# A change to a kernel

A Trainium2 kernel in raw Bass for eight cores. Each change is traced through the code before it is run; then its result is given, and at the end why.

## The inputs

From the reference program:

~~~python
kernel_name = 'mk_prb_d1_jaxref_1024_ab427d'
def setup_inputs(seed: int = 0):
    np.random.seed(seed)
    _w = jnp.asarray
    def _L0_attn_setup():
        import jax, jax.numpy as jnp
        import numpy as np
        import math
        D_MODEL = 1024
        EMB = 1024
        key = jax.random.key(seed)
        ks = jax.random.split(key, 9)
        s = 1.0 / math.sqrt(EMB)
        x = jax.random.normal(ks[0], (4, 2048, EMB), dtype=jnp.float32)
        W1 = jax.random.uniform(ks[1], (EMB, EMB), minval=-s, maxval=s)
        b1 = jax.random.uniform(ks[2], (EMB,), minval=-s, maxval=s)
        W2 = jax.random.uniform(ks[3], (EMB, EMB), minval=-s, maxval=s)
        b2 = jax.random.uniform(ks[4], (EMB,), minval=-s, maxval=s)
        W3 = jax.random.uniform(ks[5], (EMB, EMB), minval=-s, maxval=s)
        b3 = jax.random.uniform(ks[6], (EMB,), minval=-s, maxval=s)
        W4 = jax.random.uniform(ks[7], (EMB, EMB), minval=-s, maxval=s)
        b4 = jax.random.uniform(ks[8], (EMB,), minval=-s, maxval=s)
        return {'x': x, 'W1': W1, 'b1': b1, 'W2': W2, 'b2': b2, 'W3': W3, 'b3': b3, 'W4': W4, 'b4': b4}
    _L0_attn_in = _L0_attn_setup()
    def _L0_ffn_setup():
        import jax, jax.numpy as jnp
        import numpy as np
        OUT_FEATURES = 512
        IN_FEATURES = 512
        def _unfold_tt(G1, G2):
            W = jnp.einsum('abcd,cefg->abefdg', G1, G2)
            return W.reshape(OUT_FEATURES, IN_FEATURES)
        key = jax.random.key(seed)
        ks = jax.random.split(key, 5)
        std = np.sqrt(2.0 / IN_FEATURES).astype(np.float32)
        x = jax.random.normal(ks[0], (8, 4096, 2 * IN_FEATURES), dtype=jnp.float32)
        G1_R = jax.random.uniform(ks[1], (1, 32, 4, 32), jnp.float32, -std, std)
        G2_R = jax.random.uniform(ks[2], (4, 16, 1, 16), jnp.float32, -std, std)
        G1_I = jax.random.uniform(ks[3], (1, 32, 4, 32), jnp.float32, -std, std)
        G2_I = jax.random.uniform(ks[4], (4, 16, 1, 16), jnp.float32, -std, std)
        bias_real = jnp.zeros((OUT_FEATURES,), jnp.float32)
        bias_imag = jnp.zeros((OUT_FEATURES,), jnp.float32)
        return {'x': x, 'G1_R': G1_R, 'G2_R': G2_R, 'G1_I': G1_I, 'G2_I': G2_I, 'bias_real': bias_real, 'bias_imag': bias_imag}
    _L0_ffn_in = _L0_ffn_setup()
    _d = {
        "L0_attn_x": _L0_attn_in["x"],
        "L0_attn_W1": _L0_attn_in["W1"],
        "L0_attn_b1": _L0_attn_in["b1"],
        "L0_attn_W2": _L0_attn_in["W2"],
        "L0_attn_b2": _L0_attn_in["b2"],
        "L0_attn_W3": _L0_attn_in["W3"],
        "L0_attn_b3": _L0_attn_in["b3"],
        "L0_attn_W4": _L0_attn_in["W4"],
        "L0_attn_b4": _L0_attn_in["b4"],
        "L0_ffn_G1_R": _L0_ffn_in["G1_R"],
        "L0_ffn_G2_R": _L0_ffn_in["G2_R"],
        "L0_ffn_G1_I": _L0_ffn_in["G1_I"],
        "L0_ffn_G2_I": _L0_ffn_in["G2_I"],
        "L0_ffn_bias_real": _L0_ffn_in["bias_real"],
        "L0_ffn_bias_imag": _L0_ffn_in["bias_imag"],
    }
    _x0 = _d["L0_attn_x"]
    _d["L0_attn_x"] = jax.random.normal(jax.random.fold_in(jax.random.key(seed), 1), (8, 4096, 1024), dtype=_x0.dtype)
    del _x0
    return _d
~~~

## The kernel

This version passes the check below.

~~~python
import numpy as np
import concourse.bass as bass
import concourse.mybir as mybir
from concourse.bass_utils import run_bass_kernel_spmd
from contextlib import ExitStack
F32 = mybir.dt.float32
BF16 = mybir.dt.bfloat16
AF = mybir.ActivationFunctionType
ALU = mybir.AluOpType
AX = mybir.AxisListType
D = 1024
NCORES = 8
SCALE = 0.03125
T = 4096
NT = T // 128
NTB = T // 512
NGRP = NT // 4
AFOLD = 13
NPE = 8
def build_nc():
    nc = bass.Bass("TRN2", target_bir_lowering=False,
                   dynamic_dma_scratch_size=8192)
    x_d = nc.dram_tensor("x", [T, D], F32, kind="ExternalInput").ap()
    w1_d = nc.dram_tensor("W1", [D, D], F32, kind="ExternalInput").ap()
    b1_d = nc.dram_tensor("b1", [D], F32, kind="ExternalInput").ap()
    w2_d = nc.dram_tensor("W2", [D, D], F32, kind="ExternalInput").ap()
    b2_d = nc.dram_tensor("b2", [D], F32, kind="ExternalInput").ap()
    w3_d = nc.dram_tensor("W3", [D, D], F32, kind="ExternalInput").ap()
    b3_d = nc.dram_tensor("b3", [D], F32, kind="ExternalInput").ap()
    w4_d = nc.dram_tensor("W4", [D, D], F32, kind="ExternalInput").ap()
    b4_d = nc.dram_tensor("b4", [D], F32, kind="ExternalInput").ap()
    g1r_d = nc.dram_tensor("G1R", [1, 32, 4, 32], F32, kind="ExternalInput").ap()
    g2r_d = nc.dram_tensor("G2R", [4, 16, 1, 16], F32, kind="ExternalInput").ap()
    g1i_d = nc.dram_tensor("G1I", [1, 32, 4, 32], F32, kind="ExternalInput").ap()
    g2i_d = nc.dram_tensor("G2I", [4, 16, 1, 16], F32, kind="ExternalInput").ap()
    br_d = nc.dram_tensor("brl", [512], F32, kind="ExternalInput").ap()
    bi_d = nc.dram_tensor("bim", [512], F32, kind="ExternalInput").ap()
    out_d = nc.dram_tensor("out", [T, D], F32, kind="ExternalOutput").ap()
    es = ExitStack()
    E = es.enter_context
    XT = E(nc.sbuf_tensor("XT", [128, 8, T], BF16))
    V = E(nc.sbuf_tensor("V", [128, NT, D], BF16))
    A = E(nc.sbuf_tensor("A", [128, 8, D], BF16))
    Wf = E(nc.sbuf_tensor("Wf", [128, 4, 1536], BF16))
    S = E(nc.sbuf_tensor("S", [128, 2048], F32))
    Et = E(nc.sbuf_tensor("Et", [128, 4096], BF16))
    ET = E(nc.sbuf_tensor("ET", [128, 2, 32, 128], BF16))
    GT = E(nc.sbuf_tensor("GT", [128, 8, 512], BF16))
    xr = E(nc.sbuf_tensor("xr", [128, 2, D], F32))
    cb = E(nc.sbuf_tensor("cb", [128, D], F32))
    ub = E(nc.sbuf_tensor("ub", [128, D], F32))
    XS = E(nc.sbuf_tensor("XS", [128, 4, 128], BF16))
    junk = E(nc.sbuf_tensor("junk", [128, D], BF16))
    b1c = E(nc.sbuf_tensor("b1c", [128, 8], BF16))
    cc = E(nc.sbuf_tensor("cc", [128, 9], F32))
    su = E(nc.sbuf_tensor("su", [128, 1], F32))
    nsc = E(nc.sbuf_tensor("nsc", [128, 1], F32))
    rstd = E(nc.sbuf_tensor("rstd", [128, NT], F32))
    nmr = E(nc.sbuf_tensor("nmr", [128, NT], F32))
    c2 = E(nc.sbuf_tensor("c2", [128, NT], F32))
    mx8 = E(nc.sbuf_tensor("mx8", [128, 8], F32))
    mxv = E(nc.sbuf_tensor("mxv", [128, 1], F32))
    mxr = E(nc.sbuf_tensor("mxr", [128, 1], F32))
    rraw = E(nc.sbuf_tensor("rraw", [128, 1], F32))
    rrow = E(nc.sbuf_tensor("rrow", [128, 1], F32))
    ngm = E(nc.sbuf_tensor("ngm", [128, 1], F32))
    r8 = E(nc.sbuf_tensor("r8", [128, 2, 2], F32))
    rsm = E(nc.sbuf_tensor("rsm", [128, 1], F32))
    rrv = E(nc.sbuf_tensor("rrv", [128, 1], F32))
    xg = [S[:, 0:1024], S[:, 1024:2048], xr[:, 0, :], Et[:, 2048:4096].bitcast(F32)]
    b4_in = xr[:, 1, :]
    bias_in = xr[:, 1, :]
    W3raw = V[:, 8:16, :]
    W4raw = V[:, 16:24, :]
    W2raw = V[:, 24:32, :]
    W2T = XT[:, :, 3072:4096]
    W1raw = A
    W1T = V[:, 24:32, :]
    W3T = XT[:, :, 3072:4096]
    W4half = [W4raw[:, :, 0:512], W4raw[:, :, 512:1024]]
    W34 = ET[:, :, :, :].rearrange("p a b c -> p (a b c)").rearrange("p (k n) -> p k n", k=8)
    ident = XS[:, 0, :]
    bn6 = XS[:, 1, 0:96].bitcast(F32).rearrange("p (s n) -> p s n", s=4)
    bn2 = XS[:, 1, 96:112].bitcast(F32).rearrange("p (s n) -> p s n", s=4)
    vep = XS[:, 1, 112:120].bitcast(F32).unsqueeze(2)
    sd1 = XS[:, 1, 120:128].bitcast(F32).unsqueeze(2)
    xnn = [Et[:, 0:1024], Et[:, 1024:2048]]
    aflat = A[:, :, :].rearrange("p a n -> p (a n)").bitcast(F32)
    g1e = [aflat[:, 512 * ri:512 * (ri + 1)].rearrange("p (q d g) -> p q d g", q=4, d=8)
           for ri in range(2)]
    g2e = [aflat[0:64, 1024 + 128 * ri:1152 + 128 * ri].rearrange("p (d g) -> p d g", d=8)
           for ri in range(2)]
    g1x = [Wf[:, :, 1024 + 256 * ri:1280 + 256 * ri].bitcast(F32)
           .rearrange("p q (b c) -> p q b c", b=32) for ri in range(2)]
    g2x = [junk[:, 128 * ri:128 * (ri + 1)].bitcast(F32).rearrange("p (c e) -> p c e", c=4)
           for ri in range(2)]
    identF = aflat[:, 2432:2560]
    g1n = [aflat[:, 2560 + 32 * ri:2592 + 32 * ri] for ri in range(2)]
    g2n = [aflat[0:64, 2624 + 16 * ri:2640 + 16 * ri] for ri in range(2)]
    bn8 = aflat[0:24, 2656:2784]
    gtf = GT[:, :, :].rearrange("p a n -> p (a n)").bitcast(F32)
    wacc, wtmp = [gtf[:, 1024 * v:1024 * (v + 1)]
                  .rearrange("p (q b e) -> p q b e", q=2, b=32) for v in range(2)]
    rep = ub[:, :].bitcast(BF16).rearrange("p (s j n) -> p s j n", s=2, j=8)
    b2rep = rep[:, 0]
    b3rep = rep[:, 1]
    ring = E(nc.psum_tensor("ring", [128, 2048], F32))
    po = E(nc.psum_tensor("po", [128, 1024], F32))
    pf = E(nc.psum_tensor("pf", [128, 1024], F32))
    bank = [ring[:, 512 * b:512 * (b + 1)] for b in range(4)]
    pt = [bank[b].bitcast(BF16).rearrange("p (j n) -> p j n", j=8) for b in range(2)]
    big = [po, pf]
    obank = [po[:, 0:512], po[:, 512:1024], pf[:, 0:512], pf[:, 512:1024]]
    fold = ([(m, 0) for m in range(4)] + [(8, 0)] + [(m, 0) for m in range(4, 8)]
            + [(8, 1)] + [(m, 1) for m in range(8)])
    last = [pf[:, 0:512], po[:, 512:1024]]
    gps = [bank[2], bank[3]]
    g2ps = [bank[2][:, 0:64], bank[2][:, 64:128]]
    bps = bank[2][:, 128:152]
    def sem(name):
        return E(nc.semaphore(name))
    s_gtp, s_w3tp, s_w34m = sem("gtp"), sem("w3tp"), sem("w34m")
    s_xtp, s_vmm, s_w2tp = sem("xtp"), sem("vmm"), sem("w2tp")
    s_cm, s_am, s_ubm = sem("cm"), sem("am"), sem("ubm")
    s_gmm, s_smm, s_pv, s_pvl = sem("gmm"), sem("smm"), sem("pv"), sem("pvl")
    s_k1, s_k2, s_k3 = sem("k1"), sem("k2"), sem("k3")
    s_pt = [sem("pt0"), sem("pt1")]
    s_idf, s_g1e, s_rep, s_cbe = sem("idf"), sem("g1e"), sem("rep"), sem("cbe")
    s_wdv = sem("wdv")
    s_bns, s_bna, s_vep, s_nmr = sem("bns"), sem("bna"), sem("vep"), sem("nmr")
    s_c, s_ub, s_su, s_c2 = sem("c"), sem("ub"), sem("su"), sem("c2")
    s_smx, s_mxc, s_rraw, s_rrow = sem("smx"), sem("mxc"), sem("rraw"), sem("rrow")
    s_mxr, s_ngm, s_rs = sem("mxr"), sem("ngm"), sem("rs")
    s_add1, s_add2, s_add3 = sem("add1"), sem("add2"), sem("add3")
    s_rr, s_cmb = sem("rr"), sem("cmb")
    s_g2e, s_g1x, s_g2x = sem("g2e"), sem("g1x"), sem("g2x")
    s_ln, s_rstd, s_w34e = sem("ln"), sem("rstd"), sem("w34e")
    s_vev, s_ae, s_gev, s_scp, s_exp = sem("vev"), sem("ae"), sem("gev"), sem("scp"), sem("exp")
    s_id, s_nsc, s_lnap, s_wsum, s_cba = sem("id"), sem("nsc"), sem("lnap"), sem("wsum"), sem("cba")
    s_xs = sem("xs")
    d_g1 = [sem("d_g1r"), sem("d_g1i")]
    d_g2, d_bb, d_bc = sem("d_g2"), sem("d_bb"), sem("d_bc")
    d_w1t = [sem(f"d_w1t{k}") for k in range(4)]
    d_w2 = [sem(f"d_w2{k}") for k in range(4)]
    d_w1 = [sem(f"d_w1{k}") for k in range(4)]
    d_w4a = [sem(f"d_w4a{k}") for k in range(4)]
    d_w4b = sem("d_w4b")
    d_w3 = [sem(f"d_w3{k}") for k in range(8)]
    d_xg = [sem(f"d_xg{k}") for k in range(4)]
    d_xt = [sem("d_xt0"), sem("d_xt1")]
    d_xr = [sem("d_xr0"), sem("d_xr1")]
    d_t = [sem("d_t0"), sem("d_t1")]
    d_out = [sem("d_out0"), sem("d_out1")]
    def step_groups(k):
        w2 = [("w2", k - 1)] if 1 <= k < 9 else []
        return ([("xn", k + 2)] if k + 2 < NPE else []) + w2
    groups = ([("w3", m) for m in range(8)] + [("xn", 0), ("xn", 1)]
              + [g for k in range(NT) for g in step_groups(k)])
    seq = {g: q for q, g in enumerate(groups)}
    def turned(k):
        if k < NPE:
            q = seq["xn", k]
            return s_pt[q % 2], q // 2 + 1
        return d_xt[k % 2], 16 * ((k - NPE) // 2 + 1)
    def rows(k):
        return slice(k * 128, (k + 1) * 128)
    def sync_program(e):
        for ri, g1 in enumerate((g1r_d, g1i_d)):
            e.dma_start(g1n[ri], bass.AP(g1.tensor, 0, [[32, 128], [1, 32]])
                        ).then_inc(d_g1[ri], 16)
        e.wait_ge(d_w4b, 16)
        for k in range(4):
            e.dma_start(xg[k], x_d[rows(k), :]).then_inc(d_xg[k], 16)
        for k in range(NT):
            e.wait_ge(s_lnap, k + 1)
            if k >= NPE:
                if k == 24:
                    e.wait_ge(s_am, 16)
                e.dma_start_transpose(XT[:, :, rows(k)], xnn[k % 2]).then_inc(d_xt[k % 2], 16)
            if k + 4 < NT:
                e.dma_start(xg[k % 4], x_d[rows(k + 4), :]).then_inc(d_xg[k % 4], 16)
            if k in (11, 13, 15, 17):
                p = (k - 11) // 2
                if p == 0:
                    e.wait_ge(s_w2tp, 8)
                e.wait_ge(d_w1[p], 16)
                for m in (2 * p, 2 * p + 1):
                    e.dma_start_transpose(W1T[:, :, rows(m)], W1raw[:, m, :]
                                          ).then_inc(d_w1t[p], 16)
            if k == 22:
                e.dma_start(b4_in, bass.AP(b4_d.tensor, 0, [[0, 128], [1, 1024]])
                            ).then_inc(d_bb, 16)
            elif k == 27:
                e.wait_ge(s_cbe, 1)
                e.dma_start(bias_in[:, 0:512], bass.AP(br_d.tensor, 0, [[0, 128], [1, 512]])
                            ).then_inc(d_bb, 16)
                e.dma_start(bias_in[:, 512:1024], bass.AP(bi_d.tensor, 0, [[0, 128], [1, 512]])
                            ).then_inc(d_bb, 16)
        e.wait_ge(s_lnap, NT)
        e.dma_start(xr[:, 0, :], x_d[rows(0), :]).then_inc(d_xr[0], 16)
        e.wait_ge(s_cbe, 2)
        e.dma_start(xr[:, 1, :], x_d[rows(1), :]).then_inc(d_xr[1], 16)
        for i in range(NT):
            if i == 0:
                e.wait_ge(s_vmm, NT)
            elif i >= 2:
                e.wait_ge(s_pv, i - 1)
            for h in (1, 0):
                e.wait_ge(s_exp, 2 * i + 2 - h)
                e.dma_start_transpose(
                    ET[:, i % 2, 16 * h:16 * h + 16, :],
                    Et[:, 2048 * h:2048 * (h + 1)]).then_inc(d_t[h], 16)
            if i >= 1:
                o = i - 1
                e.wait_ge(s_cmb, o + 1)
                e.dma_start(out_d[rows(o), :], xr[:, o % 2, :]).then_inc(d_out[o % 2], 16)
                if i + 1 < NT:
                    e.wait_ge(d_out[o % 2], 16 * (o // 2 + 1))
                    e.dma_start(xr[:, o % 2, :], x_d[rows(i + 1), :]
                                ).then_inc(d_xr[o % 2], 16)
        o = NT - 1
        for h in range(2):
            e.wait_ge(s_cmb, NT + h)
            e.dma_start(out_d[rows(o), h * 512:(h + 1) * 512],
                        xr[:, o % 2, h * 512:(h + 1) * 512]).then_inc(d_out[o % 2], 16)
        e.wait_ge(d_out[0], 16 * (NT // 2))
        e.wait_ge(d_out[1], 16 * (NT // 2 + 1))
    def gpsimd_program(e):
        def load_pair(dst, src, k, done):
            e.dma_start(dst[:, 2 * k:2 * k + 2, :],
                        src[256 * k:256 * (k + 1), :]
                        .rearrange("(c p) n -> p c n", p=128)).then_inc(done, 16)
        def load_row(m):
            e.dma_start(W3raw[:, m, :], w3_d[rows(m), :]).then_inc(d_w3[m], 16)
        load_row(0)
        e.memset(ident[:, :], 0.0).then_inc(s_id, 1)
        e.wait_ge(s_id, 1)
        e.affine_select(out=ident[:, :], in_=ident[:, :],
                        compare_op=ALU.not_equal, fill=1.0, base=0,
                        pattern=[[-1, 128]], channel_multiplier=1).then_inc(s_id, 1)
        for m in range(1, 4):
            load_row(m)
        for p in range(4):
            load_pair(W4half[0], w4_d[:, 0:512], p, d_w4a[p])
        for m in range(4, 8):
            load_row(m)
        e.dma_start(W4half[1], w4_d[:, 512:1024].rearrange("(c p) n -> p c n", p=128)
                    ).then_inc(d_w4b, 16)
        e.memset(nsc[:, :], -SCALE).then_inc(s_nsc, 1)
        e.wait_ge(d_xg[1], 16)
        load_pair(W2raw, w2_d, 0, d_w2[0])
        load_pair(W2raw, w2_d, 1, d_w2[1])
        def ln_apply(k):
            e.wait_ge(s_nmr, k + 1)
            if k >= NPE + 2:
                e.wait_ge(d_xt[k % 2], 16 * ((k - NPE) // 2))
            elif k >= 2:
                e.wait_ge(s_xtp, k - 1)
            e.tensor_scalar(xnn[k % 2], xg[k % 4], rstd[:, k:k + 1], nmr[:, k:k + 1],
                            ALU.mult, ALU.add).then_inc(s_lnap, 1)
        for k in range(NT):
            ln_apply(k)
            if k in (1, 2):
                load_pair(W2raw, w2_d, k + 1, d_w2[k + 1])
            elif k in (4, 5, 6, 7):
                if k == 4:
                    e.wait_ge(s_gtp, 4)
                n = k - 4
                load_pair(W1raw, w1_d, n, d_w1[n])
        e.wait_ge(s_wdv, 28)
        e.tensor_tensor(Wf[:, :, 1024:1536], Wf[:, :, 0:512], Wf[:, :, 512:1024],
                        ALU.add).then_inc(s_wsum, 1)
        e.wait_ge(s_wsum, 1)
        e.tensor_tensor(Wf[:, :, 512:1024], Wf[:, :, 512:1024], Wf[:, :, 0:512],
                        ALU.subtract).then_inc(s_wsum, 1)
        e.wait_ge(s_cbe, 2)
        for i in range(NT):
            if i == 0:
                e.wait_ge(*turned(NPE - 2))
                e.wait_ge(*turned(NPE - 1))
                e.wait_ge(*turned(NT - 2))
                e.wait_ge(*turned(NT - 1))
            else:
                e.wait_ge(s_k1, i)
            e.tensor_tensor(XS[:, :, :], XT[:, 0:4, rows(i)], XT[:, 4:8, rows(i)],
                            ALU.add).then_inc(s_xs, 1)
            e.wait_ge(s_rraw, i + 1)
            e.tensor_tensor(xr[:, i % 2, :], xr[:, i % 2, :], cb[:, :],
                            ALU.add).then_inc(s_cba, 1)
    def vector_program(e):
        def stats(k):
            s = k % 4
            e.wait_ge(d_xg[k % 4], 16 * (k // 4 + 1))
            e.bn_stats(bn6[:, s, 0:6], xg[k % 4][:, 0:512]).then_inc(s_bns, 1)
            e.bn_stats(bn6[:, s, 6:12], xg[k % 4][:, 512:1024]).then_inc(s_bns, 1)
            e.wait_ge(s_bns, 2 * k + 2)
            e.bn_aggr(bn2[:, s, :], bn6[:, s, :]).then_inc(s_bna, 1)
            e.wait_ge(s_bna, k + 1)
            e.tensor_scalar_add(vep[:, s, :], bn2[:, s, 1:2], 1e-5).then_inc(s_vep, 1)
        def shift(k):
            e.wait_ge(s_rstd, k + 1)
            e.tensor_scalar(nmr[:, k:k + 1], bn2[:, k % 4, 0:1], rstd[:, k:k + 1], -1.0,
                            ALU.mult, ALU.mult).then_inc(s_nmr, 1)
        def evict_group(g):
            kind, n = g
            if seq[g] % 2:
                return
            e.wait_ge({"w3": s_w3tp, "xn": s_xtp, "w2": s_w2tp}[kind], n + 1)
            dst = {"w3": W3T, "xn": XT, "w2": W2T}[kind]
            e.tensor_copy(dst[:, :, rows(n)], pt[0]).then_inc(s_pt[0], 1)
        def step(k):
            if k + 3 < NT:
                shift(k + 3)
            for g in step_groups(k):
                evict_group(g)
            if k + 4 < NT:
                stats(k + 4)
        def weight_op(n):
            chunk, i = divmod(n, 7)
            ri, qp = divmod(chunk, 2)
            ws = [128, 2, 32, 16]
            qs = slice(2 * qp, 2 * qp + 2)
            if n:
                e.wait_ge(s_wdv, n)
            if i == 0 or i % 2 == 1:
                c = (i + 1) // 2
                e.tensor_tensor(wtmp if i else wacc,
                                g1x[ri][:, qs, :, c].unsqueeze(3).broadcast_to(ws),
                                g2x[ri][:, c, :].unsqueeze(1).unsqueeze(1).broadcast_to(ws),
                                ALU.mult).then_inc(s_wdv, 1)
            else:
                dst = (Wf[:, qs, 512 * ri:512 * (ri + 1)]
                       .rearrange("p q (b e) -> p q b e", b=32))
                e.tensor_tensor(dst if i == 6 else wacc, wacc, wtmp, ALU.add
                                ).then_inc(s_wdv, 1)
        e.wait_ge(s_id, 2)
        e.tensor_copy(identF, ident[:, :]).then_inc(s_idf, 1)
        for ri in range(2):
            e.wait_ge(d_g1[ri], 16)
            e.tensor_copy(g1e[ri], g1n[ri].rearrange("p (q d) -> p q d", q=4)
                          .unsqueeze(3).broadcast_to([128, 4, 8, 16])).then_inc(s_g1e, 1)
        evict_group(("w3", 0))
        evict_group(("w3", 2))
        e.wait_ge(s_gtp, 4)
        for ri in range(2):
            e.tensor_copy(g2x[ri].rearrange("p c e -> p (c e)"), g2ps[ri]).then_inc(s_g2x, 1)
        e.tensor_copy(b1c[:, :], bps[:, 0:8]).then_inc(s_rep, 1)
        for s in range(2):
            e.tensor_copy(rep[:, s], bps[:, 8 * s + 8:8 * s + 16].unsqueeze(2)
                          .broadcast_to([128, 8, 128])).then_inc(s_rep, 1)
        e.wait_ge(s_g2x, 2)
        e.wait_ge(s_g1x, 2)
        for n in range(4):
            weight_op(n)
        evict_group(("w3", 4))
        for n in range(4, 7):
            weight_op(n)
        evict_group(("w3", 6))
        stats(0)
        stats(1)
        shift(0)
        stats(2)
        shift(1)
        evict_group(("xn", 0))
        shift(2)
        stats(3)
        for k in range(NT):
            step(k)
            if k == 10:
                e.wait_ge(s_cm, 1)
                e.tensor_copy(cc[:, :], bank[2][:, 0:9]).then_inc(s_c, 1)
            if 10 <= k < 17:
                weight_op(2 * k - 13)
                weight_op(2 * k - 12)
            elif 17 <= k < 24:
                weight_op(k + 4)
            if k == AFOLD + 8:
                for h in range(2):
                    e.wait_ge(s_ubm, 2)
                    e.tensor_copy(ub[:, 512 * h:512 * (h + 1)], bank[2 + h]).then_inc(s_ub, 1)
                e.wait_ge(s_ub, 2)
                e.reduce_sum(su[:, :], ub[:, :], axis=AX.X).then_inc(s_su, 1)
            if k == 24:
                e.wait_ge(d_bb, 16)
                e.wait_ge(s_w34e, 10)
                e.tensor_add(cb[:, :], cb[:, :], b4_in).then_inc(s_cbe, 1)
            elif k == 28:
                e.wait_ge(d_bb, 48)
                e.wait_ge(s_cbe, 1)
                e.tensor_add(cb[:, :], cb[:, :], bias_in).then_inc(s_cbe, 1)
        e.wait_ge(s_su, 1)
        e.wait_ge(s_nmr, NT)
        e.tensor_scalar(c2[:, :], nmr[:, :], su[:, 0:1], cc[:, 8:9],
                        ALU.mult, ALU.add).then_inc(s_c2, 1)
        def add_k12(i):
            s = i % 2
            e.wait_ge(s_cba, i + 1)
            e.wait_ge(s_k2, i + 1)
            e.tensor_add(xr[:, s, 512:1024], xr[:, s, 512:1024], pf[:, 512:1024]
                         ).then_inc(s_add2, 1)
            e.wait_ge(s_k1, i + 1)
            e.wait_ge(s_add2, i + 1)
            both = xr[:, s, :].rearrange("p (h n) -> p h n", h=2)
            e.tensor_add(both, both, pf[:, 0:512].unsqueeze(1).broadcast_to([128, 2, 512])
                         ).then_inc(s_add1, 1)
        def sub_k3(i):
            s = i % 2
            e.wait_ge(s_k3, i + 1)
            e.wait_ge(s_add1, i + 1)
            e.tensor_sub(xr[:, s, 0:512], xr[:, s, 0:512], pf[:, 512:1024]
                         ).then_inc(s_add3, 1)
        def combine(o):
            e.wait_ge(s_exp, 2 * o + 2)
            e.reduce_sum(rsm[:, :], r8[:, o % 2, :], axis=AX.X).then_inc(s_rs, 1)
            e.wait_ge(s_rs, o + 1)
            e.reciprocal(rrv[:, :], rsm[:, :]).then_inc(s_rr, 1)
            e.wait_ge(s_rr, o + 1)
            e.wait_ge(s_add3, o + 1)
        e.wait_ge(s_nsc, 1)
        e.wait_ge(s_c2, 1)
        for i in range(NT):
            for tb in range(NTB):
                e.wait_ge(s_smm, NTB * i + tb + 1)
                e.reduce_max(mx8[:, tb:tb + 1], bank[tb % 4], axis=AX.X).then_inc(s_smx, 1)
                if tb == (6 if i == 1 else 2) and i >= 1:
                    sub_k3(i - 1)
                if tb == 6:
                    e.wait_ge(d_xr[i % 2], 16 * (i // 2 + 1))
                    e.scalar_tensor_tensor(junk[:, :], xr[:, i % 2, :], 1.0, ub[:, :],
                                           ALU.mult, ALU.mult,
                                           accum_out=rraw[:, :]).then_inc(s_rraw, 1)
                    e.wait_ge(s_rraw, i + 1)
                    e.tensor_scalar(rrow[:, :], rraw[:, :], rstd[:, i:i + 1],
                                    c2[:, i:i + 1], ALU.mult, ALU.add).then_inc(s_rrow, 1)
            e.wait_ge(s_smx, NTB * (i + 1))
            e.reduce_max(mxv[:, :], mx8[:, :], axis=AX.X).then_inc(s_mxc, 1)
            e.wait_ge(s_mxc, i + 1)
            e.wait_ge(s_rrow, i + 1)
            e.tensor_add(mxr[:, :], mxv[:, :], rrow[:, :]).then_inc(s_mxr, 1)
            e.wait_ge(s_mxr, i + 1)
            if i >= 1:
                e.wait_ge(s_exp, 2 * i)
            e.scalar_tensor_tensor(ngm[:, :], mxr[:, :], rrow[:, 0:1], nsc[:, :],
                                   ALU.subtract, ALU.mult).then_inc(s_ngm, 1)
            add_k12(i)
            if i >= 1:
                o = i - 1
                combine(o)
                e.wait_ge(s_pv, o + 1)
                e.scalar_tensor_tensor(xr[:, o % 2, :], po[:, :], rrv[:, 0:1],
                                       xr[:, o % 2, :], ALU.mult, ALU.add).then_inc(s_cmb, 1)
        o = NT - 1
        sub_k3(o)
        combine(o)
        for h in range(2):
            hs = slice(h * 512, (h + 1) * 512)
            e.wait_ge(s_pvl, h + 1)
            e.scalar_tensor_tensor(xr[:, o % 2, hs], last[h], rrv[:, 0:1],
                                   xr[:, o % 2, hs], ALU.mult, ALU.add).then_inc(s_cmb, 1)
    def scalar_program(e):
        def ln_rstd(k):
            e.wait_ge(s_vep, k + 1)
            e.activation(sd1[:, k % 4, :], vep[:, k % 4, :], AF.Ln).then_inc(s_ln, 1)
            e.wait_ge(s_ln, k + 1)
            e.activation(rstd[:, k:k + 1], sd1[:, k % 4, :], AF.Exp,
                         scale=-0.5).then_inc(s_rstd, 1)
        def evict_group(g):
            kind, n = g
            if seq[g] % 2 == 0:
                return
            e.wait_ge({"w3": s_w3tp, "xn": s_xtp, "w2": s_w2tp}[kind], n + 1)
            dst = {"w3": W3T, "xn": XT, "w2": W2T}[kind]
            e.activation(dst[:, :, rows(n)], pt[1], AF.Identity).then_inc(s_pt[1], 1)
        def evict_v(k):
            e.wait_ge(s_vmm, k + 1)
            e.activation(V[:, k, :], big[(k + 1) % 2][:, :], AF.Identity).then_inc(s_vev, 1)
        def step(k):
            if k >= 1:
                evict_v(k - 1)
            for g in step_groups(k):
                evict_group(g)
            if AFOLD <= k < AFOLD + 8:
                for n in (2 * (k - AFOLD), 2 * (k - AFOLD) + 1):
                    e.wait_ge(s_am, n + 1)
                    e.activation(A[:, k - AFOLD, 512 * (n % 2):512 * (n % 2 + 1)],
                                 bank[2 + n % 2], AF.Identity).then_inc(s_ae, 1)
            if k + 4 < NT:
                ln_rstd(k + 4)
        def evict_g(g):
            for c in range(8):
                e.wait_ge(s_gmm, 8 * g + c + 1)
                if c == 0:
                    if g == 0:
                        e.wait_ge(s_wdv, 28)
                        e.wait_ge(s_c, 1)
                    else:
                        e.wait_ge(s_smm, NTB * 4 * g)
                e.activation(GT[:, c, :], bank[c % 4], AF.Identity,
                             bias=cc[:, c:c + 1]).then_inc(s_gev, 1)
        def evict_w34(n0, n1):
            for n in range(n0, n1):
                m, h = fold[n]
                hs = slice(512 * h, 512 * (h + 1))
                e.wait_ge(s_w34m, n + 1)
                e.activation(W34[:, m, hs] if m < 8 else cb[:, hs], obank[n % 4],
                             AF.Identity).then_inc(s_w34e, 1)
        for ri, g2 in enumerate((g2r_d, g2i_d)):
            e.dma_start(g2n[ri], bass.AP(g2.tensor, 0, [[16, 64], [1, 16]])).then_inc(d_g2, 16)
        for s, b_d in enumerate((b1_d, b2_d, b3_d)):
            e.dma_start(bn8[8 * s:8 * s + 8, :], bass.AP(b_d.tensor, 0, [[128, 8], [1, 128]])
                        ).then_inc(d_bc, 16)
        e.wait_ge(d_g2, 32)
        for ri in range(2):
            e.activation(g2e[ri], g2n[ri].unsqueeze(1).broadcast_to([64, 8, 16]),
                         AF.Identity).then_inc(s_g2e, 1)
        evict_group(("w3", 1))
        for ri in range(2):
            e.wait_ge(s_gtp, ri + 1)
            e.activation(g1x[ri], gps[ri].rearrange("p (q b c) -> p q b c", q=4, b=32),
                         AF.Identity).then_inc(s_g1x, 1)
        evict_group(("w3", 3))
        evict_w34(0, 5)
        evict_group(("w3", 5))
        evict_w34(5, 7)
        evict_group(("w3", 7))
        evict_w34(7, 11)
        ln_rstd(0)
        evict_w34(11, 12)
        ln_rstd(1)
        evict_w34(12, 13)
        ln_rstd(2)
        evict_w34(13, 17)
        ln_rstd(3)
        evict_w34(17, 18)
        evict_group(("xn", 1))
        for k in range(NT - 1):
            step(k)
            if k == NT - 2:
                evict_g(0)
        evict_v(NT - 2)
        for i in range(NT):
            for tb in range(4):
                e.wait_ge(s_smx, NTB * i + tb + 1)
                if i >= 1 and tb == 0:
                    e.wait_ge(s_exp, 2 * i)
                e.activation(S[:, tb * 512:(tb + 1) * 512], bank[tb],
                             AF.Identity).then_inc(s_scp, 1)
            e.wait_ge(s_ngm, i + 1)
            if i >= 1:
                e.wait_ge(d_t[1], 16 * i)
            e.activation(Et[:, 2048:4096], ring[:, :], AF.Exp, bias=ngm[:, 0:1],
                         scale=SCALE, accum_out=r8[:, i % 2, 1:2]).then_inc(s_exp, 1)
            if i >= 1:
                e.wait_ge(d_t[0], 16 * i)
            e.wait_ge(s_scp, 4 * i + 4)
            e.activation(Et[:, 0:2048], S[:, :], AF.Exp, bias=ngm[:, 0:1],
                         scale=SCALE, accum_out=r8[:, i % 2, 0:1]).then_inc(s_exp, 1)
            if i == 0:
                evict_v(NT - 1)
            if i % 4 == 3 and i + 1 < NT:
                evict_g(i // 4 + 1)
    def tensor_program(e):
        def turn(g):
            kind, n = g
            q = seq[g]
            if kind == "xn":
                e.wait_ge(s_lnap, n + 1)
                src, done = xnn[n % 2], s_xtp
            else:
                d_w, raw, done = {"w3": (d_w3[n], W3raw, s_w3tp),
                                  "w2": (d_w2[n // 2], W2raw, s_w2tp)}[kind]
                e.wait_ge(d_w, 16)
                src = raw[:, n, :]
            if q >= 2:
                e.wait_ge(s_pt[q % 2], q // 2)
            for j in range(8):
                tp = e.transpose(pt[q % 2][:, j, :], src[:, rows(j)], ident[:, :])
            tp.then_inc(done, 1)
        def v_half(k, h):
            if h == 0:
                e.wait_ge(*turned(k))
                if k == 0:
                    e.wait_ge(s_w34e, 18)
                else:
                    e.wait_ge(s_vev, k - 1)
            for j in range(8):
                mm = e.matmul(big[(k + 1) % 2][:, h * 512:(h + 1) * 512],
                              XT[:, j, rows(k)], W34[:, j, h * 512:(h + 1) * 512],
                              start=(j == 0), stop=(j == 7))
            if h == 1:
                mm.then_inc(s_vmm, 1)
        def g_group(g):
            for c in range(8):
                if c >= 4:
                    e.wait_ge(s_gev, 8 * g + c - 3)
                elif g >= 1:
                    e.wait_ge(s_exp, 2 * (4 * g - 1) + 1)
                elif c == 0:
                    e.wait_ge(s_ae, 16)
                    for k in (0, 1):
                        e.wait_ge(s_pt[k], (len(groups) - 1 - k) // 2 + 1)
                    e.wait_ge(s_ub, 2)
                for k in range(8):
                    mm = e.matmul(bank[c % 4], A[:, k, rows(c)],
                                  XT[:, k, g * 512:(g + 1) * 512],
                                  start=(k == 0), stop=(k == 7))
                mm.then_inc(s_gmm, 1)
        e.wait_ge(s_idf, 1)
        turn(("w3", 0))
        turn(("w3", 1))
        for ri in range(2):
            e.wait_ge(s_g1e, ri + 1)
            for q in range(4):
                mm = e.matmul(gps[ri][:, rows(q)],
                              g1e[ri][:, q].rearrange("p d g -> p (d g)"), identF,
                              start=True, stop=True)
            mm.then_inc(s_gtp, 1)
        turn(("w3", 2))
        turn(("w3", 3))
        e.wait_ge(d_bc, 48)
        e.wait_ge(s_g1x, 1)
        e.matmul(bps, bn8, identF[0:24, 0:24], start=True, stop=True).then_inc(s_gtp, 1)
        e.wait_ge(s_g2e, 2)
        for ri in range(2):
            mm = e.matmul(g2ps[ri], g2e[ri].rearrange("p d g -> p (d g)"), identF[0:64, 0:64],
                          start=True, stop=True)
        mm.then_inc(s_gtp, 1)
        for p in range(4):
            e.wait_ge(d_w4a[p], 16)
            for m in range(4):
                if p == 0:
                    e.wait_ge(s_pt[m % 2], m // 2 + 1)
                for j in (2 * p, 2 * p + 1):
                    mm = e.matmul(obank[m], W3T[:, j, rows(m)], W4half[0][:, j, :],
                                  start=(j == 0), stop=(j == 7))
                if p == 3:
                    mm.then_inc(s_w34m, 1)
        def fold34(n0, n1):
            for n in range(n0, n1):
                m, h = fold[n]
                if h == 1:
                    e.wait_ge(d_w4b, 16)
                if m < 8:
                    e.wait_ge(s_pt[m % 2], m // 2 + 1)
                else:
                    e.wait_ge(s_rep, 3)
                e.wait_ge(s_w34e, n - 3)
                for j in range(8):
                    mm = e.matmul(obank[n % 4],
                                  W3T[:, j, rows(m)] if m < 8 else b3rep[:, j, :],
                                  W4half[h][:, j, :], start=(j == 0), stop=(j == 7))
                mm.then_inc(s_w34m, 1)
        turn(("w3", 4))
        fold34(4, 5)
        turn(("w3", 5))
        fold34(5, 6)
        turn(("w3", 6))
        fold34(6, 7)
        turn(("w3", 7))
        fold34(7, 16)
        turn(("xn", 0))
        fold34(16, 17)
        turn(("xn", 1))
        fold34(17, 18)
        def small_c():
            for b in range(2):
                e.wait_ge(s_pt[b], (len(groups) - 1 - b) // 2 + 1)
            for m in range(8):
                for j in range(8):
                    e.matmul(bank[2][:, m:m + 1], W2T[:, j, rows(m)], b1c[:, j:j + 1],
                             start=(j == 0), stop=(j == 7))
            for j in range(8):
                mm = e.matmul(bank[2][:, 8:9], b2rep[:, j, :], b1c[:, j:j + 1],
                              start=(j == 0), stop=(j == 7))
            mm.then_inc(s_cm, 1)
        def a_block(m):
            e.wait_ge(d_w1t[m // 2], 32)
            for h in range(2):
                if m >= 1:
                    e.wait_ge(s_ae, 2 * m + h - 1)
                elif h == 0:
                    e.wait_ge(s_c, 1)
                for j in range(8):
                    mm = e.matmul(bank[2 + h], W1T[:, j, rows(m)],
                                  W2T[:, j, h * 512:(h + 1) * 512],
                                  start=(j == 0), stop=(j == 7))
                mm.then_inc(s_am, 1)
        def u_row():
            for h in range(2):
                e.wait_ge(s_ae, 15 + h)
                for j in range(8):
                    mm = e.matmul(bank[2 + h], b2rep[:, j, :],
                                  W1T[:, j, h * 512:(h + 1) * 512],
                                  start=(j == 0), stop=(j == 7))
                mm.then_inc(s_ubm, 1)
        for k in range(NT - 1):
            for g in step_groups(k):
                turn(g)
            if AFOLD <= k < AFOLD + 8:
                a_block(k - AFOLD)
            if k == NT - 2:
                g_group(0)
            v_half(k, 0)
            v_half(k, 1)
            if k == 9:
                small_c()
            elif k == AFOLD + 7:
                u_row()
        def scores(i, blocks):
            for tb in blocks:
                if i == 0 and tb == NTB - 1:
                    e.wait_ge(*turned(NT - 2))
                    e.wait_ge(*turned(NT - 1))
                if tb == 0 and i % 4 == 0:
                    e.wait_ge(s_gev, 8 * (i // 4) + 8)
                if tb >= 4:
                    e.wait_ge(s_scp, 4 * i + tb - 3)
                elif tb == 0 and i % 4 != 0:
                    e.wait_ge(s_exp, 2 * (i - 1) + 1)
                for c in range(8):
                    mm = e.matmul(bank[tb % 4], GT[:, c, rows(i % 4)],
                                  XT[:, c, tb * 512:(tb + 1) * 512],
                                  start=(c == 0), stop=(c == 7))
                mm.then_inc(s_smm, 1)
        def ffn12(i):
            if i == 0:
                e.wait_ge(s_wsum, 2)
                e.wait_ge(s_vev, NT - 1)
            else:
                e.wait_ge(s_add3, i)
            for c in range(4):
                mm = e.matmul(pf[:, 512:1024], XT[:, c, rows(i)], Wf[:, c, 512:1024],
                              start=(c == 0), stop=(c == 3))
            mm.then_inc(s_k2, 1)
            e.wait_ge(s_xs, i + 1)
            if i >= 1:
                e.wait_ge(s_add1, i)
            for c in range(4):
                mm = e.matmul(pf[:, 0:512], XS[:, c, :], Wf[:, c, 0:512],
                              start=(c == 0), stop=(c == 3))
            mm.then_inc(s_k1, 1)
        def ffn3(i):
            e.wait_ge(s_add2, i + 1)
            for c in range(4):
                mm = e.matmul(pf[:, 512:1024], XT[:, 4 + c, rows(i)], Wf[:, c, 1024:1536],
                              start=(c == 0), stop=(c == 3))
            mm.then_inc(s_k3, 1)
        def values(i, h):
            if h == 1:
                if i == 0:
                    e.wait_ge(s_vev, NT)
                else:
                    e.wait_ge(s_cmb, i)
            e.wait_ge(d_t[h], 16 * (i + 1))
            for tj in range(16 * h, 16 * h + 16):
                for v in range(2):
                    mm = e.matmul(po[:, v * 512:(v + 1) * 512], ET[:, i % 2, tj, :],
                                  V[:, tj, v * 512:(v + 1) * 512],
                                  start=(tj == 16), stop=(tj == 15))
            if h == 0:
                mm.then_inc(s_pv, 1)
        for i in range(NT):
            scores(i, range(4))
            if i == 1:
                ffn3(0)
            scores(i, range(4, NTB))
            if i == 0:
                v_half(NT - 1, 0)
                v_half(NT - 1, 1)
            ffn12(i)
            if i >= 1:
                values(i - 1, 1)
                ffn3(i)
            if i % 4 == 3 and i + 1 < NT:
                g_group(i // 4 + 1)
            if i >= 1:
                values(i - 1, 0)
        e.wait_ge(s_add1, NT)
        e.wait_ge(d_t[1], 16 * NT)
        e.wait_ge(d_t[0], 16 * NT)
        for h in range(2):
            if h == 1:
                e.wait_ge(s_cmb, NT - 1)
            for tj in range(32):
                mm = e.matmul(last[h], ET[:, 1, tj, :], V[:, tj, h * 512:(h + 1) * 512],
                              start=(tj == 0), stop=(tj == 31))
            mm.then_inc(s_pvl, 1)
    with nc.Block() as block:
        block.sync(sync_program)
        block.gpsimd(gpsimd_program)
        block.vector(vector_program)
        block.tensor(tensor_program)
        block.scalar(scalar_program)
    es.close()
    nc.finalize()
    return nc
def kernel(L0_attn_x, L0_attn_W1, L0_attn_b1, L0_attn_W2, L0_attn_b2,
           L0_attn_W3, L0_attn_b3, L0_attn_W4, L0_attn_b4,
           L0_ffn_G1_R, L0_ffn_G2_R, L0_ffn_G1_I, L0_ffn_G2_I,
           L0_ffn_bias_real, L0_ffn_bias_imag):
    x = np.ascontiguousarray(np.asarray(L0_attn_x, dtype=np.float32))
    assert x.shape == (NCORES, T, D)
    c32 = lambda a: np.ascontiguousarray(np.asarray(a, dtype=np.float32))
    shared = {
        "W1": c32(L0_attn_W1), "b1": c32(L0_attn_b1),
        "W2": c32(L0_attn_W2), "b2": c32(L0_attn_b2),
        "W3": c32(L0_attn_W3), "b3": c32(L0_attn_b3),
        "W4": c32(L0_attn_W4), "b4": c32(L0_attn_b4),
        "G1R": c32(L0_ffn_G1_R), "G2R": c32(L0_ffn_G2_R),
        "G1I": c32(L0_ffn_G1_I), "G2I": c32(L0_ffn_G2_I),
        "brl": c32(L0_ffn_bias_real), "bim": c32(L0_ffn_bias_imag),
    }
    nc = build_nc()
    in_maps = [dict(shared, x=np.ascontiguousarray(x[b])) for b in range(NCORES)]
    res = run_bass_kernel_spmd(nc, in_maps, core_ids=list(range(NCORES)))
    out = np.stack([res.results[b]["out"] for b in range(NCORES)], axis=0)
    return out.astype(np.float32)
~~~

## The check

Each version is built for the chip and then run in the instruction-level simulator with its race detector on. The run must end, and the outputs must be finite and agree with the reference within bounds. A version can fail by a data race, a semaphore race, a deadlock, NaN or inf, wrong values, a read of memory that it has not written, or a refusal by the build. The simulator fills memory that was never written with NaN and refuses most reads of bytes that still belong to an earlier tile. The race detector takes semaphore waits and drains, with what follows from them, as order. Queue order serves between TensorE's matmuls and transposes, except in the row-tile case below; on another engine it does not order a compute instruction's write after an earlier compute instruction's read, whatever the distance. It also counts as data races, when nothing orders them, two engines on one PSUM bank and 32-partition quadrant, reads included; two matmuls from different row tiles of one tiling mode into one bank and quadrant; and two Pool instructions in which different Q7 cores both read or both write the same 16 partitions, the cores being counted from each operand's start partition. A wait on an engine's compute instruction covers its earlier compute instructions. Most reads of SBUF or PSUM bytes last written under another tensor's name are refused, padding included.

## Change 1, to the kernel above

~~~diff
--- before.py
+++ after.py
@@ -113,7 +113,8 @@
     obank = [po[:, 0:512], po[:, 512:1024], pf[:, 0:512], pf[:, 512:1024]]
     fold = ([(m, 0) for m in range(4)] + [(8, 0)] + [(m, 0) for m in range(4, 8)]
             + [(8, 1)] + [(m, 1) for m in range(8)])
-    last = [pf[:, 0:512], po[:, 512:1024]]
+    lcols = [slice(0, 512), slice(512, 768), slice(768, 1024)]
+    last = [pf[:, 0:512], po[:, 512:768], po[:, 768:1024]]
     gps = [bank[2], bank[3]]
     g2ps = [bank[2][:, 0:64], bank[2][:, 64:128]]
     bps = bank[2][:, 128:152]
@@ -219,12 +220,12 @@
                     e.dma_start(xr[:, o % 2, :], x_d[rows(i + 1), :]
                                 ).then_inc(d_xr[o % 2], 16)
         o = NT - 1
-        for h in range(2):
+        for h in range(3):
             e.wait_ge(s_cmb, NT + h)
-            e.dma_start(out_d[rows(o), h * 512:(h + 1) * 512],
-                        xr[:, o % 2, h * 512:(h + 1) * 512]).then_inc(d_out[o % 2], 16)
+            e.dma_start(out_d[rows(o), lcols[h]], xr[:, o % 2, lcols[h]]
+                        ).then_inc(d_out[o % 2], 16)
         e.wait_ge(d_out[0], 16 * (NT // 2))
-        e.wait_ge(d_out[1], 16 * (NT // 2 + 1))
+        e.wait_ge(d_out[1], 16 * (NT // 2 + 2))
     def gpsimd_program(e):
         def load_pair(dst, src, k, done):
             e.dma_start(dst[:, 2 * k:2 * k + 2, :],
@@ -452,11 +453,10 @@
         o = NT - 1
         sub_k3(o)
         combine(o)
-        for h in range(2):
-            hs = slice(h * 512, (h + 1) * 512)
+        for h in range(3):
             e.wait_ge(s_pvl, h + 1)
-            e.scalar_tensor_tensor(xr[:, o % 2, hs], last[h], rrv[:, 0:1],
-                                   xr[:, o % 2, hs], ALU.mult, ALU.add).then_inc(s_cmb, 1)
+            e.scalar_tensor_tensor(xr[:, o % 2, lcols[h]], last[h], rrv[:, 0:1],
+                                   xr[:, o % 2, lcols[h]], ALU.mult, ALU.add).then_inc(s_cmb, 1)
     def scalar_program(e):
         def ln_rstd(k):
             e.wait_ge(s_vep, k + 1)
@@ -778,11 +778,11 @@
         e.wait_ge(s_add1, NT)
         e.wait_ge(d_t[1], 16 * NT)
         e.wait_ge(d_t[0], 16 * NT)
-        for h in range(2):
+        for h in range(3):
             if h == 1:
                 e.wait_ge(s_cmb, NT - 1)
             for tj in range(32):
-                mm = e.matmul(last[h], ET[:, 1, tj, :], V[:, tj, h * 512:(h + 1) * 512],
+                mm = e.matmul(last[h], ET[:, 1, tj, :], V[:, tj, lcols[h]],
                               start=(tj == 0), stop=(tj == 31))
             mm.then_inc(s_pvl, 1)
     with nc.Block() as block:
~~~

### Trace

1. The hunks, in order.
- Hunk 1 adds `lcols` (columns 0:512, 512:768, 768:1024) and makes `last` three PSUM views: `pf[:, 0:512]`, `po[:, 512:768]`, `po[:, 768:1024]`.
- Hunk 2, sync tail: three stores of `xr[:, 1, lcols[h]]` to `out_d`, each after `s_cmb >= NT + h`; the final wait on `d_out[1]` becomes `16 * (NT // 2 + 2)`.
- Hunk 3, vector tail: three `scalar_tensor_tensor` ops reading `last[h]`, each after `s_pvl >= h + 1`, each incrementing `s_cmb`.
- Hunk 4, tensor tail: three groups of 32 matmuls into `last[h]` from `V[:, tj, lcols[h]]`, each incrementing `s_pvl`; the wait `s_cmb >= NT - 1` stays at `h == 1`.

2. Banks. The Trainium skill, page "PSUM — Partial Sum Buffer", gives 2 KiB per bank per partition, 512 fp32 values. `ring` is 2048 fp32 (8 KiB), `po` and `pf` are 1024 fp32 (4 KiB) each; the total is 16 KiB, all eight banks, and every size is a whole number of banks. So `po[:, 0:512]` is one bank and `po[:, 512:1024]` the next. In bytes within `po`: `last[1]` covers 2048..3072, `last[2]` covers 3072..4096. Both lie in the second bank of `po`, on all 128 partitions, thus all four quadrants. `last[0]` lies in the first bank of `pf`. Before the change the two views lay in two different banks.

3. Operand legality. The matmul for h = 1, 2 has stationary `ET[:, 1, tj, :]` (128 by 128 bf16), moving `V[:, tj, 512:768]` or `V[:, tj, 768:1024]` (256 columns), output 256 fp32 columns inside one bank. The vector op has one PSUM tensor input, `last[h]` of [128, 256], an SBUF input and output `xr[:, 1, lcols[h]]` of [128, 256], and the pointer scalar `rrv[:, 0:1]`. The stores move rows of 1 KiB. Shapes agree on each side, and no allocation grows.

4. `s_cmb` and the sync tail. The vector loop increments `s_cmb` for i = 1..31, which gives 31. The tail adds three: 32, 33, 34. Sync waits for `NT + h` = 32, 33, 34. All increments come from one engine, so each value names one instruction. The store of `xr[:, 1, 0:512]` follows the h = 0 write; the later vector writes go to columns 512:768 and 768:1024, disjoint from a store still in flight. This check closes on `e.wait_ge(s_cmb, NT + h)`.

5. `d_out` counts. In the loop o runs 0..30. Even o (0, 2, ..., 30) gives 16 stores on `d_out[0]`, 256 = `16 * (NT // 2)`. Odd o (1, ..., 29) gives 15 stores on `d_out[1]`, 240. The tail has o = 31, slot 1, three stores: 240 + 48 = 288. The new wait is 16 * 18 = 288, the full count. The last intermediate wait on `d_out[1]` is at i = 30, o = 29, for `16 * (o // 2 + 1)` = 240, passed before the tail stores are issued. No partial count is awaited.

6. `s_pvl`. TensorE increments it once per group: 1, 2, 3. VectorE waits for 1, 2, 3. Every wait can be met, since the only tensor-side wait inside the tail loop is `s_cmb >= 31`, produced in the vector loop at i = 31 after `s_pv >= 31`, which `values(30, 0)` supplies earlier. No cycle arises.

7. h = 0. Who used `pf[:, 0:512]` last? `add_k12(31)` read it, and `e.wait_ge(s_add1, NT)` stands before the tail loop. The vector read of `last[0]` follows `s_pvl >= 1`; TensorE then writes only `po`. `sub_k3(31)` reads the other bank of `pf`. The bank of `last[0]` is ordered on both sides.

8. h = 1, the write. The previous reader of `po` is the combine for o = 30, `e.scalar_tensor_tensor(xr[:, o % 2, :], po[:, :], ...)`, the 31st increment of `s_cmb`. `e.wait_ge(s_cmb, NT - 1)` covers it, and since the wait precedes group 1 it also precedes group 2. The old contents of `po` are therefore free for both groups.

9. Written-bits. Does the `start=(tj == 0)` of group 2 damage group 1? The same PSUM page states that a first matmul clears the written-bits of the whole bank but not the data, and that matmuls start and complete in program order. Group 1 ends at tj = 31 before group 2 begins at tj = 0, and no later matmul adds to columns 512:768. The sums of group 1 stay intact as data; group 2 overwrites at tj = 0 and accumulates on 768:1024. The arithmetic in isolation is right.

10. h = 2 against the vector read at h = 1. Is the bank of step 2 kept to one engine at a time? TensorE: the last matmul of group 1 carries `mm.then_inc(s_pvl, 1)`, raising it to 2. The next lines for h = 2 are the matmuls themselves; `if h == 1:` is false, so no wait stands between group 1 and group 2. VectorE: `e.wait_ge(s_pvl, h + 1)` with h = 1 passes at 2, and the op reads `po[:, 512:768]`, then raises `s_cmb` to 33. For the read to precede group 2, TensorE would need `s_cmb >= 33`; its highest wait is 31. For group 2 to precede the read, VectorE would need `s_pvl >= 3` at h = 1; it waits for 2. The waits that come between on the vector side, in `sub_k3(31)` and `combine(31)`, are on `s_k3`, `s_add1`, `s_exp`, `s_rs`, `s_rr`, `s_add3`. The only TensorE one, `s_k3 >= 32`, comes from `ffn3(31)`, issued before the tail, so none covers group 2. The 32 writes into `po[:, 768:1024]` and the read of `po[:, 512:768]` are unordered, in one bank and the same four quadrants. The PSUM page warns that different addresses within one bank and quadrant still collide, and the check counts two engines on one bank and quadrant as a data race.

11. Remaining places. The read of `last[2]` follows `s_pvl >= 3` and no matmul comes after it. `rrv` is written in `combine(31)` and covered by `e.wait_ge(s_rr, o + 1)`. The columns of `xr[:, 1, :]` were last written under `s_add1` and `s_add3`, covered by `e.wait_ge(s_add3, o + 1)`. The three vector ops touch disjoint columns of `xr`. `ET[:, 1]` is covered by the two `d_t` waits at 512, and `V` was complete at `s_vev >= NT`.

12. Weighing. Counts, shapes and written-bits close. One fault stands: group 2 on TensorE and the h = 1 read on VectorE share the second bank of `po` with no semaphore path in either direction. The missing order is in the wait structure and holds on every schedule; it is met in the tail, after everything earlier has run as before. The version is expected to fail with a PSUM bank conflict reported as a data race, ahead of any comparison of values.

Verdict before the run: it fails with a data race (chance of passing: 4 in 100).

### Result

The version failed with a data race.

~~~text
PsumBankConflict: PSUM bank conflict (core 0): DVE READ(po) and the earlier PE WRITE(po) both use PSUM bank 5, partitions 0-31, and nothing orders them: the earlier instruction is PE instruction #6088 and engine DVE is only synchronized with PE instructions through #6067.
Prior Instruction I-9282 :  PE Matmult out=[dt.float32@po_set+768:[[1024, 128], [1, 256]]] in=[dt.bfloat16@V_set+21248:[[32768, 128], [1, 256]], dt.bfloat16@ET_set+6656:[[8192, 128], [1, 128]]] start_tensor_calc=False stop_tensor_calc=False tile_size=(128, 128) tile_position=(0, 0) 
Current Instruction I-2551 : DVE TensorScalarPtr out=[dt.float32@xr_set+1536:[[2048, 128], [1, 256]]] in=[dt.float32@po_set+512:[[1024, 128], [1, 256]], dt.float32@rrv_set:[[1, 128], [1, 1]], dt.float32@xr_set+1536:[[2048, 128], [1, 256]]] op0=AluOpType.mult reverse0=False op1=AluOpType.add reverse1=False apply_transpose=False is_tensor_scalar_addr=False is_scalar_tensor_tensor=True is_tensor_tensor_scan=False negate_second_output=False  update:S[cmb]++1
~~~

## Trying a fix

Step 10 found it: DVE reads `po` from column 512 (`last[1]`), while PE #6088, past the synchronized #6067, writes from column 768 (`last[2]`), both in bank 5. The repair can separate their banks; `po[:, 0:256]` is free by `s_cmb >= 31` and needs no added wait.

~~~diff
--- before.py
+++ after.py
@@ -115,5 +115,5 @@
             + [(8, 1)] + [(m, 1) for m in range(8)])
     lcols = [slice(0, 512), slice(512, 768), slice(768, 1024)]
-    last = [pf[:, 0:512], po[:, 512:768], po[:, 768:1024]]
+    last = [pf[:, 0:512], po[:, 512:768], po[:, 0:256]]
     gps = [bank[2], bank[3]]
     g2ps = [bank[2][:, 0:64], bank[2][:, 64:128]]
~~~

The three groups now use three banks: the first of `pf`, the second of `po` and the first of `po`. The combine for o = 30 was the last reader of both `po` banks, and the wait at h = 1 covers it before group 2. Output columns still come from `lcols`, so shapes and counts are unchanged. The remaining risk is a fault in the tail that this report hid; the store counts come to 288 as awaited, so that risk is small. Chance of passing: 96 in 100.

The patched version passed the check.

The pass confirms that the tail with this bank layout ends, meets the bounds and raises no race; the patched version was not run on a chip. The patch cures the fault: the read of `last[1]` and the matmuls of the third group no longer share a bank. It adds no wait and keeps all three pieces, their separate stores and the freedom of the third group to overlap that read. No other place needs mending.

## Why change 1 failed

The rule that decides the case is in the check and in the Trainium skill, page "PSUM — Partial Sum Buffer": two engines on one bank and quadrant collide even at disjoint columns. Before the change these lines were safe because the two `last` views lay in different banks, so no wait was needed between the second group and the read of the first.

By that page a chip is harmed too: an overlap raises `PSUM_COLLISION`, status 1004, and the colliding read mostly returns wrong data (not run).

The trace in hindsight. The trace forecast the failure rightly. Steps 2 and 10 decided the case, and they hold. Step 2 took it that `po` starts on a bank boundary; the message bears this out by putting both offsets in bank 5. The patched version keeps the tail waits and the count 288, which agrees with steps 4 to 6. The trace named no second fault, and none appeared once this one was gone.

To carry over. When a change splits a PSUM output into column pieces that are evacuated while later pieces are still being written, map each piece to its 512-fp32 bank. Two pieces that share a bank and a 32-partition quadrant need a semaphore path that orders the read of one and the matmuls of the other; pieces in separate banks need none for this rule.
